# A change to a kernel

A Trainium2 kernel in raw Bass. Each change is traced through the code before it is run; then its result is given, and at the end why.

## The inputs

From the reference program:

~~~python
kernel_name = 'mk_decoder_postln_d1_seqx_r4_8f1ff5'
~~~

The reference program's inputs, by name, type and shape:

~~~text
x: float32 [32, 256, 256]
ctx_1024: float32 [32, 256, 256]
mask_BxS2_bk1: bool [32, 256]
L0_attn_ln1_w: float32 [4, 256]
L0_attn_conv_w: float32 [4, 256, 4]
L0_attn_conv_b: float32 [4, 256]
L0_attn_wi: float32 [4, 4, 64, 64]
L0_attn_wf: float32 [4, 4, 64, 64]
L0_attn_wz: float32 [4, 4, 64, 64]
L0_attn_wo: float32 [4, 4, 64, 64]
L0_attn_rker: float32 [4, 4, 64, 4, 64]
L0_attn_cell_b: float32 [4, 4, 4, 64]
L0_attn_gn_w: float32 [4, 256]
L0_attn_ln2_w: float32 [4, 256]
L0_attn_ff_up: float32 [4, 256, 672]
L0_attn_ff_down: float32 [4, 336, 256]
L0_attn_post_w: float32 [256]
L0_xattn_Wq: float32 [256, 1024]
L0_xattn_Wkv: float32 [256, 2048]
L0_xattn_Wo: float32 [1024, 256]
L0_xattn_bo: float32 [256]
L0_ffn_w_gate: float32 [1024, 256]
L0_ffn_w_up: float32 [1024, 256]
L0_ffn_w_down: float32 [256, 1024]
~~~

## The kernel

This version passes the check below. Parts that the changes do not touch are left out, as marked.

~~~python
from contextlib import ExitStack
import concourse.bass as bass
from concourse import mybir
F32 = mybir.dt.float32
F16 = mybir.dt.float16
BF16 = mybir.dt.bfloat16
U8 = mybir.dt.uint8
U32 = mybir.dt.uint32
ACT = mybir.ActivationFunctionType
ALU = mybir.AluOpType
AX_X = mybir.AxisListType.X
P = 128
B, S, D = 32, 256, 256
LAYERS, DH, TAPS, UP = 4, 64, 4, 336
HEADS = D // DH
HALF = D // P
# ... lines 17 to 30 stand in the diff
INNER = AHEADS * ADH
APAIRS = AHEADS // 2
FF = 1024
KT = S // P
CLIP = 5.0
SCALE = ADH ** -0.5
ROUND = 1.5 * 2.0 ** 23
ENGINES, DMA = 4, 16
LOG_EXP = "natural_log_exp_and_others"
SLOTS = 2
QT = S // P
SHARED = 8
def carried(nc, ctx, a):
    def sb(name, shape, dt=F32):
        return ctx.enter_context(nc.sbuf_tensor(name, shape, dt))
    k = {"gate": sb("gate", [P, QT, FF]), "hidden": sb("hidden_f32", [P, QT, FF]), "scores": sb("scores", [P, SHARED, 2 * S]),
         "sums": sb("exps_of_both_halves", [P, SHARED, S]), "x": sb("x_tokens", [P, SLOTS, QT, D]),
         "context": sb("context_features", [P, SLOTS, HALF, S]), "ff": sb("ff_raw", [P, 3, HALF * FF]),
         "post": sb("post_scale", [P, D]), "bo": sb("bo", [P, D]), "mask": sb("mask_words", [P, KT * B // 4], U32),
         "loaded": ctx.enter_context(nc.semaphore("weights2_loaded")),
         "batch_loaded": [ctx.enter_context(nc.semaphore(f"batch_loaded{i}")) for i in range(SLOTS)]}
    def flat(t):
        return t.rearrange("p a n -> p (a n)")
    pieces = [(k["mask"][:], a["mask"]), (k["post"][:], a["post"].broadcast_to([P, D])), (k["bo"][:], a["bo"].broadcast_to([P, D]))]
    for n in range(HALF):
        for c in range(0, INNER, 512):
            at = n * INNER + c
            pieces.append((flat(k["gate"][:])[:, at:at + 512], a["wq"][:, n, c:c + 512]))
            pieces.append((flat(k["hidden"][:])[:, at:at + 512], a["wkv"][:, n, c:c + 512]))
            pieces.append((flat(k["scores"][:])[:, at:at + 512], a["wkv"][:, n, INNER + c:INNER + c + 512]))
# ... lines 61 to 66 left out
    for i in range(SLOTS):
        k["pieces"].append((k["x"][:, i], a["x"][0:S, i:i + 1, :].rearrange("(q p) o d -> p q (o d)", p=P), k["batch_loaded"][i]))
        k["pieces"].append((k["context"][:, i], a["ctx"][:, :, i], k["batch_loaded"][i]))
    return k
def build(nc, a, out):
    x4 = nc.dram_tensor("x4_scratch", [STEPS, B, D], F32, kind="Internal").ap()
# ... lines 73 to 78 left out
def slstm(nc, ctx, a, x4, pieces):
    def sb(name, shape, dt=F32):
        return ctx.enter_context(nc.sbuf_tensor(name, shape, dt))
    def sem(name):
        return ctx.enter_context(nc.semaphore(name))
    bank = ctx.enter_context(nc.psum_tensor("banks", [P, 8, 512], F32))
    UPG, UPV, FD, CV = 4, 5, 6, 7
    wg = sb("gate_weights", [P, LAYERS, HALF, GATES, DH])
    rk = sb("recurrent_weights", [P, LAYERS, HALF, GATES, DH])
    up = sb("up_centred", [P, LAYERS, HALF, 2 * UP])
    down = sb("down", [UT, LAYERS, UTILES, D])
    conv_w = sb("conv_taps", [P, LAYERS, HALF, TAPS])
    conv_b = sb("conv_bias", [P, LAYERS, HALF])
    taps = sb("conv_taps_by_token", [P, TAPS, HALF, LAYERS, B])
    prod = sb("conv_products", [P, TAPS, HALF * P])
    part = sb("conv_partial_sums", [P, 2, TAPS + 1, HALF * P])
# ... lines 95 to 114 stand in the diff
    xo = sb("layer_outputs", [P, ORING, D])
    gnc = sb("centre_and_scale", [P, LAYERS, HALF, DH])
    centre = sb("centre_of_head", [P, DH])
    h = sb("h", [P, D])
    half_r = sb("half_cell_ratio", [P, D])
    ls = sb("log_normaliser", [P, D])
    v = sb("log_normaliser_minus_i", [P, D])
    fb = sb("softplus_logs", [P, D])
    sf = sb("softplus_of_minus_f", [P, D])
# ... lines 124 to 134 stand in the diff
    gl, hid = sb("gelu_of_gate", [P, UP]), sb("hidden", [P, UP])
    ht = sb("h_features", [P, HALF, P])
    xst = sb("convolved_features", [P, HALF, P])
    xnt = sb("normed_features", [P, NRING, HALF, P])
    xmt = sb("after_cell_features", [P, HALF, P])
    hidt = sb("hidden_features1", [UT, UTILES, P])
    w_loaded, w_step, up_means, w_ready = sem("weights_loaded"), sem("weights_step"), sem("up_means"), sem("weights_ready")
    made, const_made, zeroed = sem("constants_begun"), sem("constants_made"), sem("state_zeroed")
# ... lines 143 to 171 stand in the diff
        return ap.rearrange("p (h d) -> p h d", h=HEADS)
    def group(l):
        return slice(32 * l, 32 * l + 32)
    LOADS = 10
    FIRST_PIECE = 40
    with nc.Block() as block:
        @block.sync
        def _(sy):
            for dst, src in ((wg, a["gate_w"]), (rk, a["rker"]), (up, a["ff_up"]), (down, a["ff_down"]), (conv_w, a["conv_w"]), (conv_b, a["conv_b"]),
# ... lines 181 to 203 stand in the diff
                    sy.dma_start(dst, src).then_inc(done, DMA)
            sy.wait_ge(x_loaded, STEPS * DMA)
            sy.wait_ge(x_moved, STEPS * DMA)
            sy.wait_ge(x_stored, STEPS * DMA)
        @block.tensor
        def _(pe):
            def transposes(b, at, src, done):
                for n in range(HALF):
                    mm = nc.tensor.transpose(bank[:, b, at + n * P:at + (n + 1) * P], src[:, n * P:(n + 1) * P], ident[:])
                mm.then_inc(done, 1)
            def by_head(j, w, src, g0, g1):
                for n in range(HALF):
                    for l in range(LAYERS):
                        for odd in range(2):
                            r = slice(DH * odd, DH * odd + DH)
                            at = n * GATES * DH
                            mm = nc.tensor.matmul(bank[group(l), 2 * (j % 2) + odd, at + g0 * DH:at + g1 * DH], src[r, n, group(l)],
# ... lines 221 to 234 stand in the diff
                            r = slice(DH * odd, DH * odd + DH)
# ... lines 236 to 270 stand in the diff
                    for n in range(HALF):
                        mm = nc.tensor.matmul(bank[:, 2 * l + m, 0:UP], mean_w[:], up[:, l, n, m * UP:(m + 1) * UP], start=n == 0,
                                              stop=n == HALF - 1)
            mm.then_inc(up_means, 1)
# ... lines 275 to 367 stand in the diff
            dve.sem_inc(zeroed, 1)
            dve.wait_ge(w_loaded, DMA * LOADS)
            for l in range(LAYERS):
                for m in range(HALF):
                    nc.vector.tensor_scalar(up[:, l, m, :], up[:, l, m, :], ln2[:, l, m:m + 1], None, ALU.mult).then_inc(w_step, 1)
                    n += 1
            assert n == UP_SCALED, n
            dve.wait_ge(const_made, 4)
            for l in range(LAYERS):
                for m in range(HALF):
                    w_ = wg[:, l, m, 2:4, :].rearrange("p g d -> p (g d)")
                    nc.vector.tensor_scalar(w_, w_, ln1[:, l, m:m + 1], None, ALU.mult).then_inc(w_step, 1)
            nc.vector.scalar_tensor_tensor(out=conv_w[:], in0=conv_w[:], scalar=0.5, in1=ln1[:][:, :, :, None].broadcast_to(
                [P, LAYERS, HALF, TAPS]), op0=ALU.mult, op1=ALU.mult).then_inc(w_step, 1)
            for w_ in (wg, rk):
                f_ = w_[:].rearrange("p l h g d -> p (l h) g d")[:, :, 1, :]
                nc.vector.tensor_scalar(f_, f_, -1.0, None, ALU.mult).then_inc(w_step, 1)
            for r in (0, 64):
                nc.vector.tensor_scalar(centre[r:r + DH, :], ident[r:r + DH, r:r + DH], -1.0 / DH, None, ALU.add).then_inc(w_step, 1)
            n += LAYERS * HALF + 5
            dve.wait_ge(w_step, n)
            nc.vector.tensor_tensor(gnc[:].rearrange("p l n d -> p (l n) d"), gnc[:].rearrange("p l n d -> p (l n) d"),
                                    centre[:, None, :].broadcast_to([P, LAYERS * HALF, DH]), ALU.mult).then_inc(w_step, 1)
            n += 1
            for k in range(TAPS):
                w_ = conv_w[:, :, :, TAPS - 1 - k].rearrange("p l n -> p n l")
                nc.vector.tensor_copy(taps[:, k], w_[:, :, :, None].broadcast_to([P, HALF, LAYERS, B])).then_inc(w_step, 1)
            for turn_ in range(2):
                for k in range(TAPS + 1):
                    b_ = conv_b[:].rearrange("p l n -> p n l")
                    nc.vector.tensor_scalar(part[:, turn_, k].rearrange("p (n l b) -> p n l b", n=HALF, l=LAYERS),
                                            b_[:, :, :, None].broadcast_to([P, HALF, LAYERS, B]), 0.5, None, ALU.mult).then_inc(w_step, 1)
            n += TAPS + 2 * (TAPS + 1)
            f_ = rows[:, 0:1024].rearrange("p (h g d) -> p h g d", h=HEADS, g=GATES)[:, :, 1, :]
            nc.vector.tensor_scalar(f_, f_, -1.0, None, ALU.mult).then_inc(bias_made, 1)
            nc.vector.tensor_reduce(part_of[:], which[:].rearrange("p g k -> p k g"), AX_X, ALU.add).then_inc(bias_made, 1)
# ... lines 404 to 406 left out
            nc.vector.scalar_tensor_tensor(out=rows_rest[:], in0=rows[:], scalar=ROW_SCALE, in1=rows_hi[:], op0=ALU.mult,
                                           op1=ALU.subtract).then_inc(bias_made, 1)
# ... lines 409 to 411 left out
            nc.vector.tensor_tensor(rows_lo[:], rows_rest[:], rows_mid[:], ALU.subtract).then_inc(bias_made, 1)
            nc.vector.tensor_scalar(bias[0:3 * LAYERS], rows_hi[:], part_of[:, 0:1], None, ALU.mult).then_inc(bias_made, 1)
            dve.wait_ge(bias_made, 7)
            nc.vector.scalar_tensor_tensor(out=bias[0:3 * LAYERS], in0=rows_mid[:], scalar=part_of[:, 1:2], in1=bias[0:3 * LAYERS], op0=ALU.mult,
                                           op1=ALU.add).then_inc(bias_made, 1)
            dve.wait_ge(bias_made, 8)
            nc.vector.scalar_tensor_tensor(out=bias[0:3 * LAYERS], in0=rows_lo[:], scalar=part_of[:, 2:3], in1=bias[0:3 * LAYERS], op0=ALU.mult,
                                           op1=ALU.add).then_inc(bias_made, 1)
            nc.vector.tensor_scalar(pick16[0:3 * LAYERS], pick[:], 1.0 / ROW_SCALE, None, ALU.mult).then_inc(bias_made, 1)
            dve.wait_ge(up_means, 1)
            for l in range(LAYERS):
                for m in range(HALF):
                    w_ = up[:, l, m, :].rearrange("p (k n) -> p k n", k=2)
                    nc.vector.tensor_tensor(w_, w_, bank[:, 2 * l:2 * l + 2, 0:UP], ALU.subtract).then_inc(w_step, 1)
                    n += 1
            dve.wait_ge(w_step, n)
            for b in (UPG, UPV):
                nc.vector.memset(bank[:, b, :], 0.0).then_inc(w_step, 1)
                n += 1
            dve.wait_ge(w_step, n)
# ... lines 432 to 512 stand in the diff
            nc.gpsimd.memset(onesr[:], 1.0).then_inc(made, 1)
            pool.wait_ge(made, 2)
            nc.gpsimd.affine_select(out=ident[:], in_=ones[:], compare_op=ALU.is_equal, fill=0.0, base=0,
                                    pattern=[[1, P]], channel_multiplier=-1).then_inc(const_made, 1)
            nc.gpsimd.affine_select(out=which[:], in_=onesr[:, 0:3 * LAYERS].rearrange("p (g k) -> p g k", k=3), compare_op=ALU.is_equal, fill=0.0,
                                    base=0, pattern=[[3, LAYERS], [1, 3]], channel_multiplier=-1).then_inc(const_made, 1)
            nc.gpsimd.affine_select(out=pick[:].rearrange("p (g b) -> p g b", b=B), in_=onesr[:].rearrange("p (g b) -> p g b", b=B),
                                    compare_op=ALU.is_ge, fill=0.0, base=0, pattern=[[-3, LAYERS], [0, B]],
                                    channel_multiplier=1).then_inc(const_made, 1)
            pool.wait_ge(const_made, 3)
            nc.gpsimd.affine_select(out=pick[:].rearrange("p (g b) -> p g b", b=B), in_=pick[:].rearrange("p (g b) -> p g b", b=B),
# ... lines 524 to 547 stand in the diff
    def sem(name):
        return ctx.enter_context(nc.semaphore(name))
    SLOTS = 2
    QT = S // P
    RING, QUADS = 8, AHEADS // 4
    SCORES, UBANKS, OUTB, FFB = 3, 5, 5, 6
    AV, DEN = SCORES, SCORES + 1
# ... lines 555 to 558 left out
    bank = ctx.enter_context(nc.psum_tensor("banks2", [P, 8, 512], F32))
    w_hi = sb("qkv_weights_hi", [P, 3, HALF, INNER], F16)
    w_lo = sb("qkv_weights_lo", [P, 3, HALF, INNER], F16)
    wo_hi, wo_lo = sb("wo_hi", [P, APAIRS, D], F16), sb("wo_lo", [P, APAIRS, D], F16)
    gate, hf, pr, psum, xt, cb, ff_raw, post, bo, mask_words = [kept[n] for n in (
        "gate", "hidden", "scores", "sums", "x", "context", "ff", "post", "bo", "mask")]
# ... lines 565 to 574 left out
    eps = sb("eps2", [P, 1])
# ... lines 576 to 580 left out
    xc_hi = sb("batch_inputs_hi", [P, SLOTS, 2, HALF, S], F16)
    xc_lo = sb("batch_inputs_lo", [P, SLOTS, 2, HALF, S], F16)
# ... lines 583 to 587 left out
    ot = sb("attended", [P, 2, 2, S])
# ... lines 589 to 591 left out
    stat = sb("bn_stats", [P, QT, 6])
    mv = sb("mean_var", [P, QT, 2])
    lrstd, rstd = sb("log_rstd2", [P, QT]), sb("rstd2", [P, QT])
# ... lines 595 to 604 left out
    hqt = sb("hidden_features", [P, QT, FF // P, P], BF16)
# ... lines 606 to 617 left out
    unit_ready, hi_done, lo_done, v_done = sem("unit_ready"), sem("unit_hi_done"), sem("unit_lo_done"), sem("v_done")
# ... lines 619 to 622 left out
    rstd_step, x2_done, quant_step = sem("rstd_step"), sem("x2_done"), sem("quant_step")
    xqt_ready, xqt_done = sem("xqt_ready"), sem("xqt_done")
    gu_ready, gate_done, h_done, hquant_step = sem("gu_ready"), sem("gate_done"), sem("h_done"), sem("hquant_step")
    hqt_ready, hqt_done = sem("hqt_ready"), sem("hqt_done")
    down_ready, z_done, zmv_done, zrstd_step, res_done = (sem("down_ready"), sem("z_done"), sem("zmv_done"),
# ... lines 628 to 649 left out
    with nc.Block() as block:
# ... lines 651 to 729 left out
        def _(pe):
            def unit(j, u):
# ... lines 732 to 749 left out
                src = 0 if m == 0 else 1
                parts = ((w_hi, xc_hi), (w_lo, xc_hi), (w_hi, xc_lo))
                if m < 2:
                    for i in range(2):
                        for part, (w_, x_) in enumerate(parts):
                            for h in range(HALF):
                                mm = nc.tensor.matmul(bank[:, b, i * S:(i + 1) * S],
                                                      w_[:, m, h, (2 * n + i) * P:(2 * n + i + 1) * P], x_[:, j % SLOTS, src, h, :],
                                                      start=part == 0 and h == 0, stop=part == 2 and h == HALF - 1)
                else:
                    kt, c = n // 2, n % 2
                    for part, (w_, x_) in enumerate(parts):
                        for h in range(HALF):
                            mm = nc.tensor.matmul(bank[:, b, :], x_[:, j % SLOTS, src, h, kt * P:(kt + 1) * P],
# ... lines 764 to 766 left out
            def scores(j, pair):
# ... lines 768 to 771 left out
                for kt in range(KT):
                    for part, (k_, q_) in enumerate(((k_hi, q_hi), (k_lo, q_hi), (k_hi, q_lo))):
                        for hh in range(2):
                            r = slice(ADH * hh, ADH * (hh + 1))
                            mm = nc.tensor.matmul(bank[:, (2 * pair + hh) % SCORES, kt * S:(kt + 1) * S],
# ... lines 777 to 1371 left out
~~~

## The check

Each version is built for the chip and then run in the instruction-level simulator with its race detector on. The run must end, and the outputs must be finite and agree with the reference within bounds. A version can fail by a data race, a semaphore race, a deadlock, NaN or inf, wrong values, a read of memory that it has not written, or a refusal by the build. The simulator fills memory that was never written with NaN and refuses most reads of bytes that still belong to an earlier tile.

## Change 1, to the kernel above

~~~diff
--- before.py
+++ after.py
@@ -17,14 +17,16 @@
 GATES = 4
 UT = 112
 UTILES = UP // UT
-LAG = 7
-LEAD = 4
-STEPS = 284
-FIRST = LEAD + 3 * LAG + 3
+LAG = 6
+LN1_BEHIND, OUT_BEHIND = 4, 3
+LEAD = LAG - LN1_BEHIND
+FIRST = LEAD + 3 * LAG + OUT_BEHIND
+STEPS = S + FIRST
+STARTED = LEAD + 3 * LAG + 1
 XROWS = STEPS + 2
-XRING, NRING, MRING, ORING = 7, 4, 4, 4
+XRING, NRING, MRING, ORING = 6, 4, 4, 4
 ROW_SCALE = 16.0
-UP_SCALED = 34
+UP_SCALED = 39
 EPS = 1e-5
 NEVER = -1e30
 AHEADS, ADH = 16, 64
@@ -95,20 +97,20 @@
     ln1 = sb("ln1_scale", [P, LAYERS, HALF])
     ln2 = sb("ln2_scale", [P, LAYERS, HALF])
     BIAS = 2 * 512
+    H_SCALE = DH ** -0.5
     rows = sb("bias_rows", [3 * LAYERS, BIAS])
     rows_rest = sb("bias_rows_rest", [3 * LAYERS, BIAS])
     rows_hi, rows_mid, rows_lo = (sb("bias_hi", [3 * LAYERS, BIAS], F16), sb("bias_mid", [3 * LAYERS, BIAS], F16),
                                   sb("bias_lo", [3 * LAYERS, BIAS], F16))
-    bias = sb("bias_parts", [64, BIAS], F16)
+    bias = sb("bias_parts", [P, BIAS], F16)
     which = sb("which_part_of", [3 * LAYERS, LAYERS, 3])
     part_of = sb("which_part", [3 * LAYERS, 3])
     ones = sb("ones", [P, P])
     onesr = sb("ones_rows", [3 * LAYERS, P])
     pick = sb("layer_of_row", [3 * LAYERS, P])
-    pick16 = sb("layer_of_row16", [64, P], F16)
+    pick16 = sb("layer_of_row16", [P, P], F16)
     ident = sb("identity", [P, P])
     mean_w = sb("mean_over_features", [P, P])
-    eps = sb("eps", [P, 1])
     begun = sb("quarter_when_begun", [P, STEPS])
     never = sb("never_when_not_begun", [P, STEPS])
     xr = sb("layer_inputs", [P, XRING, D])
@@ -124,11 +126,14 @@
     dl = sb("minus_decay_logit", [P, D])
     spb = sb("growth_logs", [P, D])
     sp = sb("growth", [P, D])
-    zt, td, ot = sb("tanh_z", [P, D]), sb("tanh_half_d", [P, D]), sb("tanh_half_o", [P, D])
-    stat = sb("bn_stats1", [P, HEADS, 6])
+    td = sb("tanh_half_d", [P, D])
     stat2, stat1 = sb("bn_stats_ln2", [P, 6]), sb("bn_stats_ln1", [P, 6])
-    mv = sb("mean_var1", [P, HEADS + 2, 2])
-    lrs, rs = sb("log_rstd", [P, HEADS + 2]), sb("rstd", [P, HEADS + 2])
+    moments = sb("moments", [P, 18])
+    head_stat, mv2, mv1 = moments[:, 0:12].rearrange("p (n k) -> p n k", k=6), moments[:, 13:15], moments[:, 16:18]
+    variances = moments[:].rearrange("p (i k) -> p i k", k=3)[:, :, 2]
+    lrs, rstd = sb("log_rstd", [P, HEADS + 2]), sb("rstd", [P, HEADS + 2])
+    rs, rs2, rs1 = rstd[:, 0:HEADS], rstd[:, HEADS:HEADS + 1], rstd[:, HEADS + 1:HEADS + 2]
+    eps = sb("eps", [P, 1])
     yn = sb("cell_out", [P, D])
     xm = sb("after_cell", [P, MRING, D])
     xn, ct = sb("normed", [P, D]), sb("tanh_half_conv", [P, D])
@@ -143,29 +148,36 @@
     bias_made, bias_moved, first_gates = sem("bias_made"), sem("bias_moved"), sem("first_gates")
     first_x = sem("first_x_loaded")
     x_loaded, x_stored = sem("x_loaded"), sem("x4_stored")
-    ht_ready, rec_done, down_done = sem("ht_ready"), sem("recurrence_done"), sem("down_done")
-    xnt_ready, xmt_ready = sem("xnt_ready"), sem("xmt_ready")
-    conv_products, conv_done, conv_shifted = sem("conv_products"), sem("conv_done"), sem("conv_sums_shifted")
-    cen_ready, x_moved = sem("centred_ready"), sem("layer_inputs_moved")
-    hidt_ready, up_done, gates_in = sem("hidt_ready"), sem("up_done"), sem("gate_inputs_done")
-    sp_step, ht_copied, rstd_step, f_step = (sem("growth_logs_step"), sem("ht_copied"), sem("rstd_step1"),
-                                             sem("f_logs_step"))
+    xnt_ready, xmt_ready, ht_ready, hidt_ready = (sem("normed_transposed"), sem("after_cell_transposed"), sem("h_transposed"),
+                                                  sem("hidden_transposed"))
+    rec_done, cen_ready = sem("recurrence_done"), sem("centred_ready")
+    g_done, up_done, down_done = sem("gate_rows_done"), sem("up_done"), sem("down_done")
+    xnt_copied, xmt_copied, ht_copied, hidt_copied = (sem("normed_copied"), sem("after_cell_copied"), sem("h_copied"),
+                                                      sem("hidden_copied"))
+    growth_exp, growth_log, f_exp, f_log = sem("growth_exp"), sem("growth_log"), sem("f_exp"), sem("f_log")
+    log_rstd_done, rstd_done = sem("log_rstd_done"), sem("rstd_done")
     z_done, td_done, o_done, gelu_done, ct_done = (sem("tanh_z_done"), sem("tanh_d_done"), sem("tanh_o_done"),
                                                   sem("gelu_done"), sem("tanh_conv_done"))
-    xnt_copied, xmt_copied, hidt_copied = sem("xnt_copied"), sem("xmt_copied"), sem("hidt_copied")
-    gn_stat, gn_mv, ln2_stat, ln2_mv, ln1_stat, ln1_mv = (sem("gn_stat"), sem("gn_mean_var"), sem("ln2_stat"),
-                                                         sem("ln2_mean_var"), sem("ln1_stat"), sem("ln1_mean_var"))
-    grown, ls_done, xn_done, decay_step, d_ready = (sem("growth_done"), sem("normaliser_done"), sem("xn_done"),
-                                                    sem("decay_step"), sem("decay_ready"))
-    yn_done, xm_done, cell_step, h_done, hid_done, xs_done = (sem("yn_done"), sem("xm_done"), sem("cell_step"),
-                                                             sem("h_done1"), sem("hid_done"), sem("xs_done"))
-    xo_done = sem("layer_output_done")
-    cell = bank[:, FD, 0:D]
+    hid_done, grown, ls_done, v_done, sf_done, d_ready = (sem("hid_done"), sem("growth_done"), sem("normaliser_done"),
+                                                         sem("minus_i_done"), sem("softplus_done"), sem("decay_ready"))
+    gn_stat, ln2_stat, ln2_mv, ln1_stat, ln1_mv = [sem(n) for n in (
+        "gn_stat", "ln2_stat", "ln2_mean_var", "ln1_stat", "ln1_mean_var")]
+    yn_done, xm_done, xn_done, cell_added, cell_scaled, ratio_done, h_done, xs_done, xo_done = [sem(n) for n in (
+        "yn_done", "after_cell_done", "normed_done", "cell_added", "cell_scaled", "ratio_done", "h_done1", "convolved_done",
+        "layer_output_done")]
+    x_moved = sem("layer_inputs_moved")
+    taps_first, taps_second, taps_rest = sem("first_tap_done"), sem("second_tap_done"), sem("other_taps_done")
+    conv_done, sum2_done, sum3_done = sem("conv_done"), sem("sum_of_third_tap"), sem("sum_of_fourth_tap")
+    def gates_of(j):
+        q = 2 * (j % 2)
+        return bank[:, q:q + 2, :].rearrange("p r (n g d) -> p r n g d", n=HALF, g=GATES)
     def gate(j, g):
-        q = 2 * (j % 2)
-        return bank[:, q:q + 2, :].rearrange("p r (n g d) -> p (r n) g d", n=HALF, g=GATES)[:, :, g, :]
+        return gates_of(j).rearrange("p r n g d -> p (r n) g d")[:, :, g, :]
     def heads_of(ap, n):
         return ap.rearrange("p (r n d) -> p n r d", n=HALF, d=DH)[:, n]
+    def reach(engine, semaphore, count):
+        if count > 0:
+            engine.wait_ge(semaphore, count)
     def by_half(ap, order, halves_first=True):
         return ap.rearrange(f"p ({'n r d' if halves_first else order}) -> p {order}", r=2, n=HALF)
     def heads(ap):
@@ -181,23 +193,21 @@
                              (ln1, a["ln1"]), (ln2, a["ln2"]), (gnc, a["gn_w"]), (rows, a["bias"])):
                 sy.dma_start(dst[:], src).then_inc(w_loaded, DMA)
             sy.wait_ge(zeroed, 1)
-            sy.dma_start(xr[group(0), 3, :], a["x"][0]).then_inc(first_x, DMA)
+            sy.dma_start(xr[group(0), 0, :], a["x"][0]).then_inc(first_x, DMA)
             sy.wait_ge(bias_made, 10)
-            sy.dma_start(bias[32:32 + 3 * LAYERS, :], bias[0:3 * LAYERS, :]).then_inc(bias_moved, DMA)
-            sy.dma_start(pick16[32:32 + 3 * LAYERS, :], pick16[0:3 * LAYERS, :]).then_inc(bias_moved, DMA)
+            sy.dma_start(bias[64:64 + 3 * LAYERS, 512:BIAS], bias[0:3 * LAYERS, 512:BIAS]).then_inc(bias_moved, DMA)
+            sy.dma_start(pick16[64:64 + 3 * LAYERS, :], pick16[0:3 * LAYERS, :]).then_inc(bias_moved, DMA)
             sy.wait_ge(first_x, DMA)
             def row(rows_, j):
                 return rows_[j:j + 1].rearrange("o b d -> b (o d)")
             for j in range(STEPS):
-                if j > 0:
-                    sy.wait_ge(xm_done, j)
-                    sy.wait_ge(x_loaded, DMA * j)
-                sy.dma_start(xr[group(0), (j + 4) % XRING, :], row(a["x"], j + 1)).then_inc(x_loaded, DMA)
+                reach(sy, xm_done, j - 1)
+                reach(sy, x_loaded, DMA * j)
+                sy.dma_start(xr[group(0), (j + 1) % XRING, :], row(a["x"], j + 1)).then_inc(x_loaded, DMA)
                 sy.wait_ge(xo_done, j + 1)
-                if j > 0:
-                    sy.wait_ge(x_moved, DMA * j)
-                    sy.wait_ge(x_stored, DMA * j)
-                sy.dma_start(xr[32:128, (j + 3) % XRING, :], xo[0:96, j % ORING, :]).then_inc(x_moved, DMA)
+                reach(sy, x_moved, DMA * j)
+                reach(sy, x_stored, DMA * j)
+                sy.dma_start(xr[32:128, (j + 1) % XRING, :], xo[0:96, j % ORING, :]).then_inc(x_moved, DMA)
                 sy.dma_start(row(x4, j), xo[96:128, j % ORING, :]).then_inc(x_stored, DMA)
                 if 0 <= j - FIRST_PIECE < len(pieces):
                     dst, src, done = pieces[j - FIRST_PIECE]
@@ -221,14 +231,14 @@
                                                   w[r, l, n, g0:g1, :].rearrange("p g d -> p (g d)"), start=False, stop=True,
                                                   skip_group_check=True)
                 return mm
-            def add_bias(b, r, at, n):
-                rows_ = slice(32 * r, 32 * r + 3 * LAYERS)
-                return nc.tensor.matmul(bank[:, b, 0:n], pick16[rows_, :], bias[rows_, at:at + n], start=True, stop=False,
-                                        skip_group_check=True)
-            def recurrence(j):
-                pe.wait_ge(ht_copied, j + 1)
-                by_head(j, rk, ht, 0, GATES).then_inc(rec_done, 1)
-            def centred(j):
+            def add_bias(j):
+                for l in range(LAYERS):
+                    for odd in range(2):
+                        r = slice(DH * odd, DH * odd + DH)
+                        mm = nc.tensor.matmul(bank[group(l), 2 * (j % 2) + odd, :], pick16[r, group(l)], bias[r, 512 * odd:512 * odd + 512],
+                                              start=True, stop=False, skip_group_check=True)
+                return mm
+            def centred():
                 for n in range(HALF):
                     for l in range(LAYERS):
                         for odd in range(2):
@@ -236,35 +246,23 @@
                             at = UP + n * DH
                             mm = nc.tensor.matmul(bank[group(l), UPG + odd, at:at + DH], ht[r, n, group(l)], gnc[r, l, n, :],
                                                   start=n == 0, stop=True, skip_group_check=True)
-                mm.then_inc(cen_ready, 1)
-            def feed_down(j):
+                return mm
+            def feed_up(b, at):
+                for n in range(HALF):
+                    for l in range(LAYERS):
+                        mm = nc.tensor.matmul(bank[group(l), b, 0:UP], xmt[:, n, group(l)], up[:, l, n, at:at + UP], start=n == 0,
+                                              stop=n == HALF - 1, skip_group_check=True)
+                return mm
+            def feed_down():
                 for i in range(UTILES):
                     for l in range(LAYERS):
                         mm = nc.tensor.matmul(bank[group(l), FD, 0:D], hidt[:, i, group(l)], down[:, l, i, :],
                                               start=i == 0, stop=i == UTILES - 1, skip_group_check=True)
-                mm.then_inc(down_done, 1)
-            def gates_from_normed(j):
-                pe.wait_ge(ls_done, j + 1)
-                for odd in range(2):
-                    add_bias(2 * ((j + 1) % 2) + odd, odd, 512 * odd, 512)
-                by_head(j + 1, wg, xnt[:, (j - 2) % NRING], 2, GATES)
-            def gates_from_convolved(j):
-                if j > 0:
-                    pe.wait_ge(xs_done, j)
-                by_head(j + 1, wg, xst, 0, 2).then_inc(gates_in, 1)
-            def hidden_features(j):
-                pe.wait_ge(hid_done, j + 1)
-                pe.wait_ge(xmt_copied, j + 1)
+                return mm
+            def hidden_features():
                 for i in range(UTILES):
                     mm = nc.tensor.transpose(bank[0:UT, CV, i * P:(i + 1) * P], hid[:, i * UT:(i + 1) * UT], ident[:])
-                mm.then_inc(hidt_ready, 1)
-            def feed_up(b, at, n):
-                for l in range(LAYERS):
-                    mm = nc.tensor.matmul(bank[group(l), b, 0:UP], xmt[:, n, group(l)], up[:, l, n, at:at + UP], start=n == 0,
-                                          stop=n == HALF - 1, skip_group_check=True)
                 return mm
-            def feed_up_last():
-                feed_up(UPV, UP, 1).then_inc(up_done, 1)
             pe.wait_ge(w_step, UP_SCALED)
             for l in range(LAYERS):
                 for m in range(2):
@@ -275,93 +273,79 @@
             pe.wait_ge(w_ready, 1)
             pe.wait_ge(const_made, 4)
             pe.wait_ge(bias_moved, 2 * DMA)
-            for b in range(4):
-                mm = add_bias(b, b % 2, 512 * (b % 2), 512)
-            mm.then_inc(first_gates, 1)
+            add_bias(1).then_inc(first_gates, 1)
             for j in range(STEPS):
-                if j > 0:
-                    pe.wait_ge(h_done, 2 * j)
+                reach(pe, xm_done, j)
+                transposes(CV, D, xm[:, (j - 1) % MRING], xmt_ready)
+                transposes(CV, 0, xn, xnt_ready)
+                add_bias(j)
+                by_head(j, wg, xnt[:, (j - 1) % NRING], 2, GATES)
+                pe.wait_ge(xmt_copied, j + 1)
+                feed_up(UPG, 0).then_inc(g_done, 1)
+                pe.wait_ge(h_done, HALF * (j + 1))
                 transposes(FD, D, h, ht_ready)
-                if j > 0:
-                    feed_up_last()
-                recurrence(j)
-                centred(j)
-                pe.wait_ge(grown, j + 1)
-                if j > 0:
-                    pe.wait_ge(hidt_copied, j)
-                feed_down(j)
-                pe.wait_ge(xn_done, j + 1)
-                transposes(CV, 0, xn, xnt_ready)
-                gates_from_normed(j)
-                pe.wait_ge(xm_done, j + 1)
                 pe.wait_ge(xnt_copied, j + 1)
-                transposes(CV, D, xm[:, j % MRING], xmt_ready)
-                gates_from_convolved(j)
-                hidden_features(j)
-                feed_up(UPG, 0, 0)
-                feed_up(UPG, 0, 1)
-                feed_up(UPV, UP, 0)
-            feed_up_last()
+                hidden_features().then_inc(hidt_ready, 1)
+                pe.wait_ge(xs_done, j + 1)
+                by_head(j, wg, xst, 0, 2)
+                pe.wait_ge(ht_copied, j + 1)
+                by_head(j, rk, ht, 0, GATES).then_inc(rec_done, 1)
+                centred().then_inc(cen_ready, 1)
+                pe.wait_ge(hidt_copied, j + 1)
+                feed_down().then_inc(down_done, 1)
+                pe.wait_ge(yn_done, j + 1)
+                feed_up(UPV, UP).then_inc(up_done, 1)
             pe.wait_ge(up_done, STEPS)
         @block.scalar
         def _(act):
-            def copy(dst, src, done):
-                nc.scalar.activation(dst, src, ACT.Copy).then_inc(done, 1)
+            def copy(dst, src):
+                return nc.scalar.activation(dst, src, ACT.Copy)
             def both(ap):
                 return ap.rearrange("p n t -> p (n t)")
+            nc.scalar.preload_act_table(ACT.Gelu)
             act.wait_ge(first_gates, 1)
             for j in range(STEPS):
-                nc.scalar.preload_act_table_set(LOG_EXP)
-                if j > 0:
-                    act.wait_ge(d_ready, j)
-                    act.wait_ge(grown, j)
-                nc.scalar.activation(spb[:], dl[:], ACT.Exp).then_inc(sp_step, 1)
-                act.wait_ge(ht_ready, j + 1)
-                copy(both(ht[:]), bank[:, FD, D:], ht_copied)
-                act.wait_ge(sp_step, 2 * j + 1)
-                act.wait_ge(ht_copied, j + 1)
-                nc.scalar.activation(bank[:, FD, D:], spb[:], ACT.Ln, bias=1.0).then_inc(sp_step, 1)
-                act.wait_ge(gn_mv, HEADS * (j + 1))
-                if j > 0:
-                    act.wait_ge(ln2_mv, j)
-                    act.wait_ge(ln1_mv, j)
-                nc.scalar.activation(lrs[:], mv[:, :, 1], ACT.Ln, bias=eps[:]).then_inc(rstd_step, 1)
-                act.wait_ge(rstd_step, 2 * j + 1)
-                nc.scalar.activation(rs[:], lrs[:], ACT.Exp, scale=-0.5).then_inc(rstd_step, 1)
-                act.wait_ge(rec_done, j + 1)
-                nc.scalar.activation(heads(fb[:]), gate(j, 1), ACT.Exp).then_inc(f_step, 1)
-                act.wait_ge(f_step, 2 * j + 1)
-                nc.scalar.activation(fb[:], fb[:], ACT.Ln, bias=1.0).then_inc(f_step, 1)
-                nc.scalar.preload_act_table(ACT.Gelu)
-                if j > 0:
-                    act.wait_ge(up_done, j)
-                act.wait_ge(yn_done, j + 1)
-                nc.scalar.activation(gl[:], bank[:, UPG, 0:UP], ACT.Gelu, scale=rs[:, HEADS:HEADS + 1]).then_inc(gelu_done, 1)
-                act.wait_ge(xnt_ready, j + 1)
-                copy(both(xnt[:, j % NRING]), bank[:, CV, 0:D], xnt_copied)
-                act.wait_ge(decay_step, 2 * j + 2)
-                nc.scalar.activation(heads(zt[:]), gate(j, 2), ACT.Tanh).then_inc(z_done, 1)
                 act.wait_ge(d_ready, j + 1)
                 nc.scalar.activation(td[:], dl[:], ACT.Tanh, scale=-0.5).then_inc(td_done, 1)
-                act.wait_ge(xmt_ready, j + 1)
-                copy(both(xmt[:]), bank[:, CV, D:], xmt_copied)
-                nc.scalar.activation(heads(ot[:]), gate(j, 3), ACT.Tanh, scale=0.5).then_inc(o_done, 1)
+                reach(act, yn_done, j)
+                reach(act, rstd_done, j)
+                nc.scalar.activation(gl[:], bank[:, UPG, 0:UP], ACT.Gelu, scale=rs2).then_inc(gelu_done, 1)
+                act.wait_ge(xnt_ready, j + 1)
+                copy(both(xmt[:]), bank[:, CV, D:]).then_inc(xmt_copied, 1)
+                copy(both(xnt[:, j % NRING]), bank[:, CV, 0:D]).then_inc(xnt_copied, 1)
                 act.wait_ge(conv_done, j + 1)
                 nc.scalar.activation(ct[:], part[:, j % 2, 0], ACT.Tanh).then_inc(ct_done, 1)
+                nc.scalar.preload_act_table_set(LOG_EXP)
+                nc.scalar.activation(spb[:], dl[:], ACT.Exp).then_inc(growth_exp, 1)
+                act.wait_ge(growth_exp, j + 1)
+                act.wait_ge(h_done, HALF * (j + 1))
+                nc.scalar.activation(gate(j - 1, 1), heads(spb[:]), ACT.Ln, bias=1.0).then_inc(growth_log, 1)
                 act.wait_ge(hidt_ready, j + 1)
-                copy(both(hidt[:]), bank[0:UT, CV, 0:UTILES * P], hidt_copied)
-            act.wait_ge(hidt_copied, STEPS)
+                copy(both(hidt[:]), bank[0:UT, CV, 0:UTILES * P]).then_inc(hidt_copied, 1)
+                act.wait_ge(ln1_mv, j + 1)
+                nc.scalar.activation(lrs[:], variances, ACT.Ln, bias=eps[:]).then_inc(log_rstd_done, 1)
+                act.wait_ge(log_rstd_done, j + 1)
+                nc.scalar.activation(rstd[:], lrs[:], ACT.Exp, scale=-0.5).then_inc(rstd_done, 1)
+                act.wait_ge(rec_done, j + 1)
+                nc.scalar.activation(heads(fb[:]), gate(j, 1), ACT.Exp).then_inc(f_exp, 1)
+                act.wait_ge(f_exp, j + 1)
+                nc.scalar.activation(fb[:], fb[:], ACT.Ln, bias=1.0).then_inc(f_log, 1)
+                nc.scalar.preload_act_table(ACT.Gelu)
+                act.wait_ge(sf_done, j + 1)
+                nc.scalar.activation(gate(j, 3), gate(j, 3), ACT.Tanh, scale=0.5).then_inc(o_done, 1)
+                nc.scalar.activation(gate(j, 2), gate(j, 2), ACT.Tanh).then_inc(z_done, 1)
+            act.wait_ge(z_done, STEPS)
         @block.vector
         def _(dve):
             n = 0
             for buf, val in ((xr, 0.0), (h, 0.0), (half_r, 0.0), (ls, NEVER), (dl, 0.0), (xm, 0.0), (xst, 0.0), (prod, 0.0), (hid, 0.0),
-                             (hidt, 0.0), (xnt, 0.0), (xmt, 0.0), (yn, 0.0), (mv, 0.0), (eps, EPS), (mean_w, 1.0 / D), (begun, 0.25),
-                             (never, 0.0)):
+                             (hidt, 0.0), (xnt, 0.0), (xmt, 0.0), (gl, 0.0), (xn, 0.0), (v, 0.0), (sf, 0.0), (rstd, 0.0), (eps, EPS), (bias, 0.0), (pick16, 0.0),
+                             (mean_w, 1.0 / D), (begun, 0.25 * H_SCALE), (never, 0.0)):
                 nc.vector.memset(buf[:], val).then_inc(w_step, 1)
                 n += 1
             dve.wait_ge(w_step, n)
             for l in range(LAYERS):
-                nc.vector.memset(begun[group(l), 0:LAG * l + LEAD], 0.0).then_inc(w_step, 1)
+                nc.vector.memset(begun[group(l), 0:LAG * l + LEAD + 1], 0.0).then_inc(w_step, 1)
                 nc.vector.memset(never[group(l), 0:LAG * l + LEAD + 1], NEVER).then_inc(w_step, 1)
                 n += 2
             dve.wait_ge(w_step, n)
@@ -432,81 +416,81 @@
             dve.wait_ge(bias_made, 10)
             dve.sem_inc(w_ready, 1)
             dve.wait_ge(first_gates, 1)
+            def ratio_to_h(j, n):
+                return nc.vector.scalar_tensor_tensor(out=h[:, n * P:(n + 1) * P].rearrange("p (r d) -> p r d", r=2),
+                                                      in0=gates_of(j - 1)[:, :, n, 3, :], scalar=1.0, in1=heads_of(half_r[:], n),
+                                                      op0=ALU.add, op1=ALU.mult)
             for j in range(STEPS):
-                if j > 0:
-                    dve.wait_ge(h_done, 2 * j)
-                for i in range(HEADS):
-                    at = P * (i % HALF) + DH * (i // HALF)
-                    nc.vector.bn_stats(stat[:, i, :], h[:, at:at + DH]).then_inc(gn_stat, 1)
-                dve.wait_ge(gn_stat, HEADS * (j + 1))
-                for i in range(HEADS):
-                    nc.vector.bn_aggr(mv[:, i, :], stat[:, i, :]).then_inc(gn_mv, 1)
-                dve.wait_ge(sp_step, 2 * j + 2)
-                nc.vector.scalar_tensor_tensor(out=sp[:], in0=bank[:, FD, D:], scalar=40.0, in1=dl[:], op0=ALU.min,
+                cell = gate(j - 1, 2)
+                reach(dve, sf_done, j)
+                nc.vector.scalar_tensor_tensor(out=dl[:], in0=v[:], scalar=-60.0, in1=sf[:], op0=ALU.max,
+                                               op1=ALU.subtract).then_inc(d_ready, 1)
+                reach(dve, xm_done, j)
+                nc.vector.bn_stats(stat2[:], xm[:, (j - 1) % MRING]).then_inc(ln2_stat, 1)
+                reach(dve, z_done, j)
+                nc.vector.scalar_tensor_tensor(out=cell, in0=heads(half_r[:]), scalar=-2.0 / H_SCALE, in1=cell, op0=ALU.mult,
+                                               op1=ALU.add).then_inc(cell_added, 1)
+                dve.wait_ge(cell_added, j + 1)
+                dve.wait_ge(td_done, j + 1)
+                nc.vector.scalar_tensor_tensor(out=cell, in0=heads(td[:]), scalar=1.0, in1=cell, op0=ALU.add,
+                                               op1=ALU.mult).then_inc(cell_scaled, 1)
+                dve.wait_ge(ln2_stat, j + 1)
+                nc.vector.bn_aggr(mv2, stat2[:]).then_inc(ln2_mv, 1)
+                dve.wait_ge(cell_scaled, j + 1)
+                nc.vector.scalar_tensor_tensor(out=heads(half_r[:]), in0=cell,
+                                               scalar=0.25 * H_SCALE if j >= STARTED else begun[:, j:j + 1],
+                                               in1=heads(half_r[:]), op0=ALU.mult, op1=ALU.add).then_inc(ratio_done, 1)
+                dve.wait_ge(ratio_done, j + 1)
+                ratio_to_h(j, 0).then_inc(h_done, 1)
+                dve.wait_ge(gelu_done, j + 1)
+                reach(dve, up_done, j)
+                nc.vector.scalar_tensor_tensor(out=hid[:], in0=bank[:, UPV, 0:UP], scalar=rs2, in1=gl[:], op0=ALU.mult,
+                                               op1=ALU.mult).then_inc(hid_done, 1)
+                ratio_to_h(j, 1).then_inc(h_done, 1)
+                dve.wait_ge(ct_done, j + 1)
+                nc.vector.scalar_tensor_tensor(out=xst[:].rearrange("p n t -> p (n t)"), in0=ct[:], scalar=1.0, in1=part[:, j % 2, 0],
+                                               op0=ALU.add, op1=ALU.mult).then_inc(xs_done, 1)
+                reach(dve, x_moved, DMA * j)
+                reach(dve, x_loaded, DMA * j)
+                nc.vector.bn_stats(stat1[:], xr[:, j % XRING, :]).then_inc(ln1_stat, 1)
+                dve.wait_ge(ht_ready, j + 1)
+                nc.vector.tensor_scalar(ht[:].rearrange("p n t -> p (n t)"), bank[:, FD, D:], 1.0 / H_SCALE, None,
+                                        ALU.mult).then_inc(ht_copied, 1)
+                for n in range(HALF):
+                    dve.wait_ge(h_done, HALF * j + n + 1)
+                    nc.vector.bn_stats(head_stat[:, n, :], h[:, n * P:(n + 1) * P].rearrange("p (r d) -> p d r", r=2)).then_inc(gn_stat, 1)
+                dve.wait_ge(ln1_stat, j + 1)
+                nc.vector.bn_aggr(mv1, stat1[:]).then_inc(ln1_mv, 1)
+                dve.wait_ge(growth_log, j + 1)
+                nc.vector.scalar_tensor_tensor(out=heads(sp[:]), in0=gate(j - 1, 1), scalar=40.0, in1=heads(dl[:]), op0=ALU.min,
                                                op1=ALU.max).then_inc(grown, 1)
                 dve.wait_ge(grown, j + 1)
-                nc.vector.scalar_tensor_tensor(out=heads(ls[:]), in0=heads(sp[:]), scalar=never[:, j:j + 1],
-                                               in1=gate(j - 1, 0), op0=ALU.add, op1=ALU.add).then_inc(ls_done, 1)
-                dve.wait_ge(rstd_step, 2 * j + 2)
-                nc.vector.tensor_scalar(by_half(xn[:], "r n d"), by_half(xr[:, (j + 2) % XRING, :], "r n d", False), mv[:, HEADS + 1, 0:1], rs[:, HEADS + 1:HEADS + 2],
+                if j < STARTED:
+                    nc.vector.scalar_tensor_tensor(out=heads(ls[:]), in0=heads(sp[:]), scalar=never[:, j:j + 1], in1=gate(j - 1, 0),
+                                                   op0=ALU.add, op1=ALU.add).then_inc(ls_done, 1)
+                else:
+                    nc.vector.tensor_tensor(heads(ls[:]), heads(sp[:]), gate(j - 1, 0), ALU.add).then_inc(ls_done, 1)
+                dve.wait_ge(rstd_done, j + 1)
+                nc.vector.tensor_scalar(by_half(xn[:], "r n d"), by_half(xr[:, j % XRING, :], "r n d", False), mv1[:, 0:1], rs1,
                                         ALU.subtract, ALU.mult).then_inc(xn_done, 1)
-                dve.wait_ge(f_step, 2 * j + 1)
-                dve.wait_ge(ls_done, j + 1)
-                nc.vector.tensor_tensor(heads(v[:]), heads(ls[:]), gate(j, 0), ALU.subtract).then_inc(decay_step, 1)
-                dve.wait_ge(f_step, 2 * j + 2)
-                nc.vector.scalar_tensor_tensor(out=heads(sf[:]), in0=heads(fb[:]), scalar=40.0, in1=gate(j, 1),
-                                               op0=ALU.min, op1=ALU.max).then_inc(decay_step, 1)
-                dve.wait_ge(decay_step, 2 * j + 2)
-                nc.vector.scalar_tensor_tensor(out=dl[:], in0=v[:], scalar=-60.0, in1=sf[:], op0=ALU.max,
-                                               op1=ALU.subtract).then_inc(d_ready, 1)
                 dve.wait_ge(cen_ready, j + 1)
                 nc.vector.tensor_tensor(yn[:].rearrange("p (r n d) -> p r n d", r=2, n=HALF),
                                         bank[:, UPG:UPG + 2, UP:UP + P].rearrange("p r (n d) -> p r n d", n=HALF),
-                                        rs[:, 0:HEADS].rearrange("p (r n) -> p r n", r=2)[:, :, :, None].broadcast_to(
+                                        rs.rearrange("p (n r) -> p r n", n=HALF)[:, :, :, None].broadcast_to(
                                             [P, 2, HALF, DH]), ALU.mult).then_inc(yn_done, 1)
+                dve.wait_ge(f_exp, j + 1)
+                dve.wait_ge(ls_done, j + 1)
+                nc.vector.tensor_tensor(heads(v[:]), heads(ls[:]), gate(j, 0), ALU.subtract).then_inc(v_done, 1)
+                dve.wait_ge(f_log, j + 1)
+                nc.vector.scalar_tensor_tensor(out=heads(sf[:]), in0=heads(fb[:]), scalar=40.0, in1=gate(j, 1), op0=ALU.min,
+                                               op1=ALU.max).then_inc(sf_done, 1)
+                dve.wait_ge(yn_done, j + 1)
+                nc.vector.tensor_tensor(xm[:, j % MRING], yn[:], xr[:, (j - 3) % XRING, :], ALU.add).then_inc(xm_done, 1)
                 dve.wait_ge(down_done, j + 1)
-                if j >= ORING:
-                    dve.wait_ge(x_moved, DMA * (j - ORING + 1))
-                    dve.wait_ge(x_stored, DMA * (j - ORING + 1))
+                reach(dve, x_moved, DMA * (j - ORING + 1))
+                reach(dve, x_stored, DMA * (j - ORING + 1))
                 nc.vector.tensor_tensor(xo[:, j % ORING], bank[:, FD, 0:D], xm[:, (j - 2) % MRING], ALU.add).then_inc(xo_done, 1)
-                dve.wait_ge(yn_done, j + 1)
-                nc.vector.tensor_tensor(xm[:, j % MRING], yn[:], xr[:, (j - 2) % XRING, :], ALU.add).then_inc(xm_done, 1)
-                dve.wait_ge(gelu_done, j + 1)
-                nc.vector.scalar_tensor_tensor(out=hid[:], in0=bank[:, UPV, 0:UP], scalar=rs[:, HEADS:HEADS + 1], in1=gl[:],
-                                               op0=ALU.mult, op1=ALU.mult).then_inc(hid_done, 1)
-                dve.wait_ge(z_done, j + 1)
-                dve.wait_ge(xo_done, j + 1)
-                nc.vector.scalar_tensor_tensor(out=cell, in0=half_r[:], scalar=-2.0, in1=zt[:], op0=ALU.mult,
-                                               op1=ALU.add).then_inc(cell_step, 1)
-                dve.wait_ge(td_done, j + 1)
-                dve.wait_ge(cell_step, 3 * j + 1)
-                nc.vector.scalar_tensor_tensor(out=cell, in0=td[:], scalar=1.0, in1=cell, op0=ALU.add,
-                                               op1=ALU.mult).then_inc(cell_step, 1)
-                dve.wait_ge(cell_step, 3 * j + 2)
-                nc.vector.scalar_tensor_tensor(out=half_r[:], in0=cell, scalar=begun[:, j:j + 1], in1=half_r[:], op0=ALU.mult,
-                                               op1=ALU.add).then_inc(cell_step, 1)
-                dve.wait_ge(o_done, j + 1)
-                dve.wait_ge(cell_step, 3 * j + 3)
-                for n in range(HALF):
-                    nc.vector.scalar_tensor_tensor(out=h[:, n * P:(n + 1) * P].rearrange("p (r d) -> p r d", r=2), in0=heads_of(ot[:], n),
-                                                   scalar=1.0, in1=heads_of(half_r[:], n), op0=ALU.add,
-                                                   op1=ALU.mult).then_inc(h_done, 1)
-                dve.wait_ge(ct_done, j + 1)
-                dve.wait_ge(gates_in, j + 1)
-                nc.vector.scalar_tensor_tensor(out=xst[:].rearrange("p n t -> p (n t)"), in0=ct[:], scalar=1.0, in1=part[:, j % 2, 0],
-                                               op0=ALU.add, op1=ALU.mult).then_inc(xs_done, 1)
-                dve.wait_ge(xm_done, j + 1)
-                nc.vector.bn_stats(stat2[:], xm[:, j % MRING]).then_inc(ln2_stat, 1)
-                dve.wait_ge(ln2_stat, j + 1)
-                nc.vector.bn_aggr(mv[:, HEADS, :], stat2[:]).then_inc(ln2_mv, 1)
-                dve.wait_ge(x_moved, DMA * (j + 1))
-                if j > 0:
-                    dve.wait_ge(x_loaded, DMA * j)
-                nc.vector.bn_stats(stat1[:], xr[:, (j + 3) % XRING, :]).then_inc(ln1_stat, 1)
-                dve.wait_ge(ln1_stat, j + 1)
-                nc.vector.bn_aggr(mv[:, HEADS + 1, :], stat1[:]).then_inc(ln1_mv, 1)
-            dve.wait_ge(xs_done, STEPS)
-            dve.wait_ge(ln1_mv, STEPS)
+            dve.wait_ge(xo_done, STEPS)
         @block.gpsimd
         def _(pool):
             nc.gpsimd.memset(ones[:], 1.0).then_inc(made, 1)
@@ -524,24 +508,25 @@
                                     compare_op=ALU.is_ge, fill=0.0, base=2, pattern=[[3, LAYERS], [0, B]],
                                     channel_multiplier=-1).then_inc(const_made, 1)
             pool.wait_ge(w_ready, 1)
+            def products(i, n, j):
+                return nc.gpsimd.tensor_tensor(prod[:, i:i + n], xnt[:, j % NRING].rearrange("p n t -> p (n t)")[:, None, :].broadcast_to(
+                    [P, n, HALF * P]), taps[:, i:i + n].rearrange("p k n l b -> p k (n l b)"), ALU.mult)
             for j in range(STEPS):
-                new, old = part[:, j % 2], part[:, 1 - j % 2]
-                if j > 0:
-                    pool.wait_ge(conv_products, 3 * j)
-                    pool.wait_ge(conv_shifted, 2 * j)
+                new, old = part[:, j % 2], part[:, (j + 1) % 2]
+                reach(pool, taps_rest, j)
+                nc.gpsimd.tensor_tensor(new[:, 3], prod[:, 3], new[:, 4], ALU.add).then_inc(sum3_done, 1)
+                reach(pool, xnt_copied, j)
+                reach(pool, conv_done, j)
+                products(1, 1, j - 1).then_inc(taps_second, 1)
+                products(0, 1, j - 1).then_inc(taps_first, 1)
+                pool.wait_ge(taps_first, j + 1)
+                reach(pool, sum2_done, j)
                 nc.gpsimd.tensor_tensor(new[:, 0:2], prod[:, 0:2], old[:, 1:3], ALU.add).then_inc(conv_done, 1)
-                pool.wait_ge(xn_done, j + 1)
-                nc.gpsimd.tensor_tensor(new[:, 2], prod[:, 2], old[:, 3], ALU.add).then_inc(conv_shifted, 1)
-                pool.wait_ge(d_ready, j + 1)
-                nc.gpsimd.tensor_tensor(new[:, 3], prod[:, 3], old[:, 4], ALU.add).then_inc(conv_shifted, 1)
+                nc.gpsimd.tensor_tensor(new[:, 2], prod[:, 2], old[:, 3], ALU.add).then_inc(sum2_done, 1)
                 pool.wait_ge(xnt_copied, j + 1)
-                pool.wait_ge(conv_done, j + 1)
-                pool.wait_ge(conv_shifted, 2 * j + 2)
-                for i, n, after, count in ((0, 1, xm_done, j + 1), (1, 1, cell_step, 3 * j + 1), (2, 2, xs_done, j + 1)):
-                    pool.wait_ge(after, count)
-                    nc.gpsimd.tensor_tensor(prod[:, i:i + n], xnt[:, j % NRING].rearrange("p n t -> p (n t)")[:, None, :].broadcast_to(
-                        [P, n, HALF * P]), taps[:, i:i + n].rearrange("p k n l b -> p k (n l b)"), ALU.mult).then_inc(conv_products, 1)
-            pool.wait_ge(conv_products, 3 * STEPS)
+                pool.wait_ge(sum2_done, j + 1)
+                products(2, 2, j).then_inc(taps_rest, 1)
+            pool.wait_ge(taps_rest, STEPS)
 def attend_and_feed(nc, ctx, a, x4, out, kept):
     def sb(name, shape, dt=F32):
         return ctx.enter_context(nc.sbuf_tensor(name, shape, dt))
~~~

### Trace

1. Hunks in order.
 - Constants: LAG 6, LEAD 2, FIRST 23, STEPS 279, STARTED 21, XRING 6, UP_SCALED 39.
 - `bias` and `pick16` widen to 128 partitions; H_SCALE is new.
 - `zt`, `ot`, `stat`, `mv` go; `moments` [P,18] with views `head_stat`, `mv2`, `mv1`, `variances`, and `rstd` with views `rs`, `rs2`, `rs1`, come.
 - Semaphores are renamed and split; `gates_of` and `reach` are new.
 - Sync: first row to `xr` slot 0, bias copies to partition 64, loads and moves to slot `(j + 1) % XRING`.
 - PE: `add_bias` per layer and odd half, new loop order.
 - ACT: tanh and growth log in place in gate banks 0-3.
 - DVE: new memsets, cell kept in gate banks, new order.
 - Pool: products split over two steps.

2. UP_SCALED. The memset list holds xr to hid 9, hidt to pick16 11, then mean_w, begun, never 3: 23. Group memsets add 8, the ln2 scaling 8: 39, so `assert n == UP_SCALED` holds.

3. Token schedule. Layer 0 token t: LN1 at step t, `xnt` at t+1, gates at t+2, cell at t+3, and xm adds `xr[:, (j - 3) % XRING]`, which is token t's slot. LN2 is at t+4, and hid, down and xo at t+5. The move at s = t+5 fills slot t+6, so LAG = 6. The last layer's first output is at 18+5 = 23 = FIRST; token 255 finishes at 278, the last step. `begun` is zero for 0..2 on layer 0 and 0..20 on layer 3, so STARTED = 21 agrees.

4. Bias. `add_bias` multiplies 64 rows, of which 12 carry data. Are rows 12..63 and 76..127 clean? Both buffers are memset, and the copies land on rows 64..75 with columns 512.. for odd. Rows 0 and 64 are two row tiles, and they write different banks (`2 * (j % 2) + odd`), so the row-tile collision does not arise.

5. Moments. Columns 2, 5, 8, 11, 14, 17 feed the log. Head columns come from two `bn_stats` over interleaved r, in order (n r); `rs.rearrange("p (n r) -> p r n")` matches. The 1/8 scale on h fits a 64-element sum of squares in those columns; `ht` is multiplied by 8 again. The layout of `bn_stats` output is something the Trainium skill does not say; the scale is consistent with a count times variance. All six columns are written before `act.wait_ge(ln1_mv, j + 1)`, whose increment follows them on DVE.

6. Gate banks, step 5: A = banks of parity 1, B = banks 0,1. B is touched by DVE for cell and h; ACT writes gate 1 after `h_done` 12; DVE comes back after `growth_log` 6. PE writes B again at step 6 only after `xm_done` 6, later on DVE than `ls`. A: PE to `rec_done`, ACT exp, DVE v after `f_exp`, sf after `f_log`, ACT tanh after `sf_done`, DVE at step 6 after `z_done`. No pair overlaps. The PSUM page's rule that any two engines on one bank and quadrant collide is therefore met.

7. Other banks. FD: PE transpose after `h_done`, DVE copy, feed_down after `ht_copied`, xo after `down_done`. CV: hidden_features spans columns 0..383, into the xm half, yet follows `xnt_copied`, which follows the xmt copy. UPG: gelu after `yn_done` j, overwritten after `xmt_copied`. UPV: hid precedes the second `h_done`, centred follows it, and feed_up follows `yn_done`. `centred` starts only at n == 0, so the second half finds clear bits and overwrites.

8. Deadlock at step 0. dl, td, cell, h0, gelu, hid, h1 run; PE passes `xmt_copied` 1, then transposes h; conv needs no earlier copy; ct, xs, ht copy, by_head, cen follow; growth log frees hidt, and rstd frees yn. Every wait has a producer ahead of it.

9. Pool. conv adds taps of `xnt[(j-1)]`; prod[2], prod[3] hold the same token from `products(2, 2, j)` one step earlier. The sums give taps on t, t-1, t-2, t-3. Waits `taps_first`, `sum2_done`, `conv_done`, `taps_rest` cover the reads, with sum3 and `taps_second` earlier on the same queue.

10. `xr` ring in steady state. Load j writes slot (j+1)%6, last read by xm at step j-2; `reach(sy, xm_done, j - 1)` covers it. At step 100 DVE waits `x_loaded` and `x_moved` 1600, covering loads and moves 0..99, the last of which fill slot 100 % 6 = 4.

11. First trip of that ring. Row 0 arrives through `sy.dma_start(xr[group(0), 0, :], a["x"][0]).then_inc(first_x, DMA)`. DVE at j = 0 does `reach(dve, x_moved, DMA * j)` and `reach(dve, x_loaded, DMA * j)` with counts 0, so `reach` emits no wait. Then `bn_stats(stat1[:], xr[:, 0, :])` reads slot 0, and the xn op reads it again. What orders these reads after the row 0 DMA?

12. Before the change DVE waited `x_moved` DMA*(j+1) ahead of stat1, so step 0 needed move 0, issued after `sy.wait_ge(first_x, DMA)`. That wait is gone. Candidates now: DVE waits `first_gates`; PE gave it after `bias_moved` 2*DMA. Sync issues both bias copies before `sy.wait_ge(first_x, DMA)`, so `bias_moved` says nothing of that wait. The DMA page of the Trainium skill states that two DMAs are not ordered by sharing an engine or queue; only the full completion semaphore shows landed data. The other waits of step 0 (among them `td_done`, `gelu_done`, `ct_done`, `ht_ready`, `rstd_done`) lead to ACT, PE and Pool, none of which waits for `first_x`. Sync's first later signal to DVE is `x_loaded` or `x_moved` at step 1. The few omitted DVE lines sit in the bias arithmetic and print no such wait.

13. Would timing hide it? The row DMA starts early, so its values probably land in time, but no happens-before edge joins DMA write and DVE read on slot 0, partitions 0..31.

14. Weighing. Banks, counts, schedule and waits close elsewhere; the unordered read of `xr` slot 0 at j = 0 stands on every schedule. The forecast is a data race on the first layer-input row.

Verdict before the run: it fails with a data race (chance of passing: 18 in 100).

### Result

The version failed with a data race.

~~~text
RaceCondition: Single-core race (core 0)
READ(layer_inputs) without proper synchronization with prior op WRITE(layer_inputs) that updates first_x_loaded to 16, but this READ only waited on first_x_loaded >= 0. The prior op is SDMA packets on HWDGE queue of SP (qSPDynamicHW) engines 0,1,2,3,4,5,6,7,8,9,10,11,12,13,14,15 (#10 on engine 0).
Prior Instruction I-63 :  SP DMACopy wait:S[state_zeroed]>=1 out=[dt.float32@layer_inputs_set:[[1536, 32], [1, 256]]] in=[dt.float32@in_x_set:[[256, 32], [1, 256]]] queue=qSPDynamicHW mode=Copy oob_is_err=True cce_op=AluOpType.bypass single_packet=False ant_dge_precooked=True  update:S[first_x_loaded]+=16
Current Instruction I-43224 : DVE BNStats out=[dt.float32@bn_stats_ln1_set:[[6, 128], [1, 6]]] in=[dt.float32@layer_inputs_set:[[1536, 128], [1, 256]]]  update:S[ln1_stat]++1
~~~

## Why change 1 failed

Another version passed the same check. Against the failing version:

~~~diff
--- before.py
+++ after.py
@@ -416,6 +416,7 @@
             dve.wait_ge(bias_made, 10)
             dve.sem_inc(w_ready, 1)
             dve.wait_ge(first_gates, 1)
+            dve.wait_ge(first_x, DMA)
             def ratio_to_h(j, n):
                 return nc.vector.scalar_tensor_tensor(out=h[:, n * P:(n + 1) * P].rearrange("p (r d) -> p r d", r=2),
                                                       in0=gates_of(j - 1)[:, :, n, 3, :], scalar=1.0, in1=heads_of(half_r[:], n),
~~~

The message names the pair: the SP DMA that writes row 0 into `layer_inputs` and updates `first_x_loaded` to 16, and a DVE `BNStats` that waited for `first_x_loaded >= 0`, that is, not at all.

In the code the write is `sy.dma_start(xr[group(0), 0, :], a["x"][0]).then_inc(first_x, DMA)`. The read is `nc.vector.bn_stats(stat1[:], xr[:, j % XRING, :])` at j = 0, slot 0. Ahead of it stand `reach(dve, x_moved, DMA * j)` and `reach(dve, x_loaded, DMA * j)`; at j = 0 both counts are 0, and `reach` emits nothing.

The old line `dve.wait_ge(x_moved, DMA * (j + 1))` needed move 0, which sync issues only after `sy.wait_ge(first_x, DMA)`. That carried the order to DVE. The surviving `first_gates` wait does not pass on sync's wait on `first_x`: it descends from `bias_moved`, whose DMAs are issued before sync waits on `first_x`.

The rule comes from the DMA page of the Trainium skill: only the full completion semaphore shows that data has landed. The repair adds `dve.wait_ge(first_x, DMA)` before the loop, a real cure, since the read then follows that semaphore.

On a chip the read is likewise unordered and could see the zeroed slot, though the early DMA would probably have landed; not run.

The trace in hindsight. The forecast was right. Steps 11 and 12 decided it: both `reach` counts are 0 at j = 0, and `bias_moved` says nothing of sync's wait on `first_x`. The message confirms the pair and the missing wait. Step 10's closing of the ring holds from step j = 1 on; the read at j = 0 is the exception, which step 11 raises.

Recounted: UP_SCALED 23 + 8 + 8 = 39, FIRST 2 + 18 + 3 = 23, STEPS 279. One phrase of step 1 is off: only the tanh ops run in place, while the growth log reads `spb` and writes `gate(j - 1, 1)`. 

Step 5 left the layout of `bn_stats` output open as unknown. Step 12 mentions omitted DVE lines in the bias arithmetic; the message bears out that none waits for `first_x`. The passing version, which differs by one wait, settles in the simulator the doubts on banks, moments and deadlock.

To carry over. When a change relaxes a loop's DMA wait from count `j + 1` to `j`, check trip 0: a first load signalled on a semaphore of its own may have been ordered only through the wait that was relaxed.
